# A change to a kernel

A Trainium2 kernel in raw Bass. Each change is traced through the code before it is run; then its result is given, and at the end why.

## The inputs

From the reference program:

~~~python
kernel_name = 'mk_hybrid_d1_jaxref_r8_ac2b22'
~~~

The reference program's inputs, by name, type and shape:

~~~text
L0_attn_a_x: float32 [4, 512, 128]
L0_attn_a_norm_weight: float32 [128]
L0_attn_a_w_qkv: float32 [384, 128]
L0_attn_a_temperature: float32 [8, 1, 1]
L0_attn_a_w_out: float32 [128, 128]
L0_attn_b_W_qkv: float32 [128, 384]
L0_attn_b_b_qkv: float32 [384]
L0_attn_b_W_proj: float32 [128, 128]
L0_attn_b_b_proj: float32 [128]
L0_ffn_router_w: float32 [8, 128]
L0_ffn_actor_w1: float32 [50, 128]
L0_ffn_actor_b1: float32 [50]
L0_ffn_actor_w2: float32 [6, 50]
L0_ffn_actor_b2: float32 [6]
L0_ffn_gate_w: float32 [8, 336, 128]
L0_ffn_up_w: float32 [8, 336, 128]
L0_ffn_down_w: float32 [8, 128, 336]
~~~

## The kernel

This version passes the check below. Parts that the changes do not touch are left out, as marked.

~~~python
from contextlib import ExitStack
import concourse.bass as bass
from concourse import mybir
F32 = mybir.dt.float32
F32R = mybir.dt.float32r
BF16 = mybir.dt.bfloat16
ALU = mybir.AluOpType
ACT = mybir.ActivationFunctionType
AX_X = mybir.AxisListType.X
P = 128
NB = 4
T = 512
NT = T // P
D = 128
H, DH = 8, 16
E, I, CH = 8, 336, 21
KMAX, AH = 6, 50
LN_EPS, RMS_EPS = 1e-5, 1e-6
B_SCALE = 8 ** -0.5 / 10
X10, X25, X85, X95 = (-2.1972245773362196, -1.0986122886681098, 1.7346010553881064, 2.9444389791664403)
AFTER_POOL = 1.6
DVE_NORMS = 3
NSL, NT2 = 2, 16
WCH = 3
WCOLS = WCH * P
NPIECES = 3 * CH // WCH
NEG = -1e30
C_QKV, C_OUT, C_BPROJ, C_ROUTER, C_BQKV, C_ACTOR = 0, 384, 512, 640, 648, 1032
C_ALL = C_ACTOR + P
PRELUDE = [("stats", "A", 0), ("warm", 0), ("xn", "A", 0), ("ag", 0), ("xT", "A", 0), ("ar", 0), ("wph", 0), ("wph", 1),
# ... lines 31 to 34 left out
WARM = (12, 2, 4, 7, 10)
A_STEPS = [(0, "stats"), (1, "xn"), (4, "ag"), (4, "xT"), (5, "ar"), (7, "asim"), (8, "ass"), (9, "ascale"),
# ... lines 37 to 44 left out
ROUTED_LATE = (0, 1, 2)
B_STEPS = [(0, "stats"), (2, "xn"), (4, "xT"), (5, "xl"), (7, "bqk", 0), (8, "bqk", 1), (8, "bqkl", 0),
# ... lines 47 to 53 left out
F_STEPS = [(0, "stats"), (1, "xn"), (4, "xT"), (5, "xl"), (6, "route"), (7, "rexp"), (7, "inner", 0),
           (10, "inner", 1), (9, "rsum"), (12, "rrank"), (12, "tanh"), (13, "gelu"), (15, "act"),
           (15, "actk"), (18, "sbc")]
A_STARTS = (6, 24)
B_STARTS = (29, 48, 67, 90)
M_START = 7
SHIFTS = 1
F_AHEAD = 22
TURNS = dict(xT=1, wv=1, ag=1, ar=1, asim=1, asT=1, am=1, am2=1, y=1, route=2, act=1, sbc=1, yT=1,
             bqk=1, bv=1, bs=1, bpT=1, bo=1, wbT=1, wvp=1, bvp=1)
FREED_BY = dict(asim="ascale", asT="amax", act="actk")
POOL_COST = dict(wp=1.2, um=1.4, stats=1.4, ass=.8, bqkl=1.4, actk=1.1, inner=1)
COST = dict(stats=(0, 0, 1.2), xn=(0, 1.2, 0), xT=(.4, .5, 0), xl=(0, 0, .6), ag=(.9, .3, 0), ar=(.5, .4, .4),
# ... lines 67 to 72 left out
DEBT = 0.1
def thread(kind, b, steps, start):
    norm = ("stats", "xn", "xT", "xl")
    return [start, [(s[0], (s[1], kind, b) if s[1] in norm else (s[1], b) + s[2:])
                    for s in steps], 0]
# ... lines 78 to 145 left out
    def products(k, most):
        for _ in range(most):
            j = len(um_end)
            if ("uk", j) in done and ("sbc", j // CH) in done and pool_free[0] < k + 1:
                add(("um", j))
                um_end.append(pool_free[0])
            if downs[0] < len(um_end) and um_end[downs[0]] + AFTER_POOL <= k:
                add(("down", downs[0]))
                downs[0] += 1
# ... lines 155 to 189 left out
    assert not any(th[1] for th in threads)
# ... lines 191 to 195 left out
def build(nc, x_d, small_d, gate_d, up_d, down_d, w2_d, cols_d, rows_d, out_d):
    steps, norm_no = plan()
    turn_of = {}
# ... lines 199 to 204 left out
    split_no = {s[1:]: i for i, s in enumerate(s for s in steps if s[0] == "xT" and s[1] != "A")}
# ... lines 206 to 208 left out
    with ExitStack() as ctx:
        base = (nc.sbuf_base + 63) // 64 * 64
        cursor = [base]
        def sb(name, shape, dt=F32):
            size = 1
            for n in shape[1:]:
                size *= n
            size = (size * (2 if dt == BF16 else 4) + 31) // 32 * 32
            t = nc.alloc_sbuf_tensor_at(name, shape, dt, offset=cursor[0])
            cursor[0] += size
            return t
        X = sb("X", [P, NB * NT, D])
        WGh, WGl = (sb(n, [P, CH, P], F32R) for n in ("WGh", "WGl"))
        WUh, WUl = (sb(n, [P, CH, P], F32R) for n in ("WUh", "WUl"))
        WD = sb("WD", [P, CH, P])
        raw = sb("raw", [P, C_ALL])
        SWh, SWl = (sb(n, [P, C_ALL - C_BQKV], F32R) for n in ("SWh", "SWl"))
        ident = sb("ident", [P, P])
# ... lines 227 to 232 left out
        ones = sb("ones", [P, 1])
# ... lines 234 to 236 left out
        xhF = [sb(f"xhF{i}", [P, T], F32R) for i in range(2)]
        xlF = [sb(f"xlF{i}", [P, T], F32R) for i in range(2)]
        xns = [sb(f"xn{i}", [P, NT, D]) for i in range(2)]
# ... lines 240 to 259 left out
        YT = sb("YT", [P, T])
# ... lines 261 to 263 left out
        xaT = [sb(f"xaT{i}", [P, T]) for i in range(2)]
        gram, wvT, wo, mix, mixw = (sb(n, [P, P]) for n in ("gram", "wvT", "wo", "mix", "mixw"))
        gw, qsq = sb("gw", [P, 2, P]), sb("qsq", [P, 2, P])
        ss, rs = (sb(n, [P, 2]) for n in ("ss", "rs"))
# ... lines 268 to 278 left out
        PT = sb("PT", [P, NT, T])
# ... lines 280 to 286 left out
        bank = [ctx.enter_context(nc.psum_tensor(f"bank{i}", [P, 512], F32)) for i in range(8)]
        OACC = bank[7]
        def sem(name):
            return ctx.enter_context(nc.semaphore(name))
# ... lines 291 to 294 left out
        consts_ready = sem("consts_ready")
# ... lines 296 to 298 left out
        bq_ready = sem("bq_ready")
        wn_ready = sem("wn_ready")
        swh_ready, swl_ready = sem("swh_ready"), sem("swl_ready")
        wh_ready, wl_dve, wl_pool = sem("wh_ready"), sem("wl_dve"), sem("wl_pool")
        stats_ready, rstd_ready, xn_ready, xh_ready = (sem(n) for n in ("stats_ready", "rstd_ready", "xn_ready", "xh_ready"))
        xn_act = sem("xn_act")
        m_full = [sem(f"m_full{i}") for i in range(3)]
        m_free = [sem(f"m_free{i}") for i in range(3)]
        gw_ready, sums_ready, norms_ready, simx_ready, aexp_done, ari_ready, wo_ready = (
            sem(n) for n in ("gw_ready", "sums_ready", "norms_ready", "simx_ready", "aexp_done", "ari_ready", "wo_ready"))
        exp8_ready, factor_ready, inner_ready, th_ready, g_ready, sx_ready = (
            sem(n) for n in ("exp8_ready", "factor_ready", "inner_ready", "th_ready", "g_ready", "sx_ready"))
        pr_ready, chosen_ready = sem("pr_ready"), sem("chosen_ready")
        pe_sub = sem("pe_sub")
        g_full, silu_done, u_full, t2_done, a_done = (sem(n) for n in ("g_full", "silu_done", "u_full", "t2_done", "a_done"))
# ... lines 314 to 318 left out
        stored = sem("stored")
        def m_bank(t):
            return bank[4 + t % 3]
        def wait_full(eng, t):
            eng.wait_ge(m_full[t % 3], t // 3 + 1)
        def wait_free(eng, t):
            eng.wait_ge(m_free[t % 3], t // 3 + 1)
        def wait_xn(eng, seq):
            if seq < DVE_NORMS:
                eng.wait_ge(xn_ready, seq + 1)
            else:
                eng.wait_ge(xn_act, seq - DVE_NORMS + 1)
        def n_free(t):
            return m_free[t % 3]
        def piece_of(j):
            hi, lo = ((WGh, WGl), (WUh, WUl))[j % 3]
            at = slice(j // 3 * WCOLS, j // 3 * WCOLS + WCOLS)
            return (w[:, :, :].rearrange("p c n -> p (c n)")[:, at] for w in (hi, lo))
        block = ctx.enter_context(nc.Block())
        @block.sync
        def _(sp):
            xv = x_d.rearrange("b (i p) c -> p b i c", p=P)
            sp.dma_start(X[:, 0:NT, :], xv[:, 0]).then_inc(x_loaded[0], 16)
            sp.dma_start(raw[:, 0:C_OUT], small_d[:, 0:C_OUT]).then_inc(qkv_loaded, 16)
            sp.dma_start(cols[:, :], cols_d).then_inc(qkv_loaded, 16)
            for j in range(2):
                sp.dma_start(stage[j][:, :], (gate_d, up_d)[j][:, 0:WCOLS]).then_inc(stage_loaded[j], 16)
            sp.dma_start(raw[:, C_OUT:C_ALL], small_d[:, C_OUT:C_ALL]).then_inc(small_loaded, 16)
            sp.dma_start(X[:, NT:2 * NT, :], xv[:, 1]).then_inc(x_loaded[1], 16)
            sp.dma_start(rows[:, :], rows_d.partition_broadcast(P)).then_inc(rows_loaded, 16)
            sp.dma_start(w2[:, 0:KMAX], w2_d).then_inc(rows_loaded, 16)
            for j in range(2, NPIECES):
                at = j // 3 * WCOLS
                to = WD[:, j // 3 * WCH:j // 3 * WCH + WCH, :].rearrange("p c n -> p (c n)") if j % 3 == 2 else stage[j][:, :]
                sp.dma_start(to, (gate_d, up_d, down_d)[j % 3][:, at:at + WCOLS]).then_inc(stage_loaded[j], 16)
                if j in (8, 9):
                    b = j - 6
# ... lines 356 to 362 left out
        def _(pool):
            did = [0]
            def chain(ins):
                did[0] += 1
                ins.then_inc(pool_did, 1)
                pool.wait_ge(pool_did, did[0])
            def head_mask():
                for e in range(H):
                    own = hmask[:, e * DH:e * DH + DH]
                    chain(pool.memset(own, 0.0))
                    chain(pool.affine_select(out=own, in_=own, compare_op=ALU.is_ge, fill=NEG, base=-e * DH,
                                             pattern=[[0, DH]], channel_multiplier=1))
                    r = pool.affine_select(out=own, in_=own, compare_op=ALU.is_ge, fill=NEG, base=e * DH + DH - 1,
                                           pattern=[[0, DH]], channel_multiplier=-1)
                r.then_inc(consts_ready, 1)
            chain(pool.memset(ident[:, :], 0.0))
            chain(pool.affine_select(out=ident[:, :], in_=ident[:, :], compare_op=ALU.not_equal, fill=1.0,
                                     base=0, pattern=[[-1, P]], channel_multiplier=1))
            pool.memset(ones[:, :], 1.0)
            pool.memset(nhalf[:, :], -0.5).then_inc(consts_ready, 1)
            for s in steps:
                kind = s[0]
                if kind == "stats":
                    _, what, b = s
                    seq = norm_no[what, b]
                    if seq == 0:
                        pool.wait_ge(consts_ready, 1)
                    pool.wait_ge(stats_ready, seq + 1)
                    mv, rt, rstd = mvs[seq % 2], rts[seq % 2], rstds[seq % 2]
# ... lines 392 to 397 left out
                    r = pool.tensor_tensor(rstd[:, :], rt[:, :], nhalf[:, :], ALU.pow)
                    if seq >= DVE_NORMS:
                        chain(r)
                        r = pool.tensor_tensor(nmrs[seq % 2][:, :], nms[seq % 2][:, :], rstd[:, :], ALU.mult)
                    r.then_inc(rstd_ready, 1)
                    if seq == 0:
                        head_mask()
                if kind == "ass":
                    b = s[1]
                    pool.wait_ge(sums_ready, b + 1)
                    if b:
                        wait_free(pool, turn_of["asT", b - 1])
                    pool.tensor_tensor(rs[:, :], ss[:, :], nhalf[:, 0:2], ALU.pow).then_inc(norms_ready, 1)
                if kind == "bqkl":
                    _, b, j = s
                    wait_free(pool, turn_of["bqk", b, j])
                    full, hi, lo = ((qF, qh, ql), (kF, kh, kl))[j]
                    pool.tensor_tensor(lo[:, :], full[:, :], hi[:, :].bitcast(F32), ALU.subtract).then_inc(qkl_ready, 1)
                if kind == "actk":
                    n = s[1]
# ... lines 418 to 420 left out
                    pool.tensor_tensor(sx[:, :, :, :], rk[:, :, :].unsqueeze(3).to_broadcast([P, NT, E, P // E]),
                                       pr[:, :, :].unsqueeze(3).to_broadcast([P, NT, E, P // E]), ALU.mult).then_inc(sx_ready, 1)
                if kind == "inner" and s[2] == 0:
                    wait_free(pool, turn_of["route", s[1]] + 1)
                    pool.tensor_scalar(hq[:, :], hq[:, :], 0.044715, 1.0, ALU.mult, ALU.add).then_inc(factor_ready, 1)
                if kind == "inner" and s[2] == 1:
                    pool.wait_ge(factor_ready, s[1] + 1)
                    pool.tensor_tensor(hq[:, :], hq[:, :], xa[:, :], ALU.mult).then_inc(inner_ready, 1)
                if kind == "wp":
                    j = s[1]
                    pool.wait_ge(wh_ready, 2 * (j // 3) + j % 3 + 1)
                    hi, lo = piece_of(j)
                    pool.tensor_tensor(lo, stage[j][:, :], hi.bitcast(F32), ALU.subtract).then_inc(wl_pool, 1)
                if kind == "um":
                    k = s[1]
# ... lines 436 to 441 left out
                    else:
                        pool.wait_ge(silu_done, k + 1)
                        by = sl[k % NSL]
                    pool.tensor_tensor(t2[k % NT2][:, :], t2[k % NT2][:, :], by[:, :], ALU.mult).then_inc(a_done, 1)
        @block.scalar
        def _(act):
            act.wait_ge(qkv_loaded, 32)
            act.activation(etemp[:, :], cols[:, 5:6], ACT.Exp).then_inc(etemp_ready, 1)
            for s in steps:
# ... lines 451 to 457 left out
                        r = act.activation(xns[seq % 2][:, i, :], X[:, NT * (b % NB) + i, :], ACT.Identity,
                                           bias=nmrs[seq % 2][:, i:i + 1], scale=rstds[seq % 2][:, i:i + 1])
                    r.then_inc(xn_act, 1)
                if kind == "xT":
                    _, what, b = s
                    t = turn_of[s]
                    wait_full(act, t)
                    if what == "A":
                        if b >= 2:
                            wait_full(act, turn_of["y", b - 2])
                        act.activation(xaT[b % 2][:, :], m_bank(t)[:, :], ACT.Copy).then_inc(n_free(t), 1)
                        continue
                    if what == "F" and b >= 2:
                        act.wait_ge(u_full, CH * (b - 1))
                    if what == "B" and b:
                        wait_full(act, turn_of["bv", b - 1])
                    dst = xhF[b % 2] if what == "F" else xhS
                    act.activation(dst[:, :], m_bank(t)[:, :], ACT.Copy).then_inc(xh_ready, 1)
                if kind == "wv":
                    t = turn_of[s]
                    wait_full(act, t)
                    act.activation(wvT[:, :], m_bank(t)[:, 0:P], ACT.Copy).then_inc(n_free(t), 1)
                if kind == "ag":
                    b = s[1]
                    t = turn_of[s]
                    if b:
                        wait_full(act, turn_of["ar", b - 1])
                    wait_full(act, t)
                    act.activation(gram[:, :], m_bank(t)[:, 0:P], ACT.Copy).then_inc(n_free(t), 1)
                if kind == "ar":
                    b = s[1]
                    t = turn_of[s]
                    if b:
                        wait_full(act, turn_of["asim", b - 1])
                    wait_full(act, t)
                    act.activation(gw[:, :, :].rearrange("p r c -> p (r c)"), m_bank(t)[:, 0:2 * P], ACT.Copy).then_inc(gw_ready, 1)
                if kind == "aexp":
                    b = s[1]
                    act.wait_ge(simx_ready, b + 1)
                    if b:
                        wait_full(act, turn_of["am", b - 1])
                    act.activation(attn[:, :], sim[:, :], ACT.Exp, bias=amx[:, 0:1], accum_out=ars[:, 0:1])\
                       .then_inc(aexp_done, 1)
                if kind == "am":
# ... lines 502 to 505 left out
                    wait_full(act, t)
                    act.activation(mix[:, :], m_bank(t)[:, 0:P], ACT.Copy).then_inc(n_free(t), 1)
                if kind == "am2":
                    b = s[1]
# ... lines 510 to 512 left out
                    wait_full(act, t)
                    act.activation(mixw[:, :], m_bank(t)[:, 0:P], ACT.Copy).then_inc(n_free(t), 1)
                if kind == "swh":
                    act.wait_ge(small_loaded, 16)
                    act.activation(SWh[:, 0:2 * P], raw[:, C_BQKV:C_BQKV + 2 * P], ACT.Copy)
                    act.activation(SWh[:, 3 * P:4 * P], raw[:, C_ACTOR:C_ALL], ACT.Copy)
                    act.activation(router[:, 0:E], raw[:, C_ROUTER:C_ROUTER + E], ACT.Copy).then_inc(swh_ready, 1)
                    act.activation(bq[:, :], cols[:, 1:2], ACT.Copy, scale=B_SCALE).then_inc(bq_ready, 1)
                if kind in ("wp", "wph") and s[1] % 3 != 2:
                    j = s[1]
                    act.wait_ge(stage_loaded[j], 16)
                    hi, _lo = piece_of(j)
                    act.activation(hi, stage[j ][:, :], ACT.Copy).then_inc(wh_ready, 1)
                if kind == "rexp":
                    act.wait_ge(pe_sub, s[1] + 1)
                    act.activation(pe_[:, :, :], pe_[:, :, :], ACT.Exp).then_inc(exp8_ready, 1)
                if kind == "route":
# ... lines 530 to 535 left out
                    act.activation(hq[:, :], m_bank(t + 1)[0:AH, :], ACT.Square, bias=cols[0:AH, 4:5])\
                       .then_inc(n_free(t + 1), 1)
                if kind == "tanh":
                    n = s[1]
# ... lines 540 to 582 left out
                if kind == "bpT":
# ... lines 584 to 586 left out
                    if b:
                        wait_full(act, turn_of["bo", b - 1, 0])
                    act.activation(PT[:, j, :], m_bank(t)[:, :], ACT.Copy).then_inc(n_free(t), 1)
                if kind == "wbT":
                    t = turn_of[s]
                    wait_full(act, t)
                    act.activation(wbT[:, :], m_bank(t)[:, 0:P], ACT.Copy).then_inc(n_free(t), 1)
                if kind == "wvp":
                    t = turn_of[s]
                    wait_full(act, t)
                    act.activation(wvp[:, :], m_bank(t)[:, 0:P], ACT.Copy).then_inc(n_free(t), 1)
                    wait_free(act, t)
                    act.activation(SWh[:, 2 * P:3 * P], wvp[:, :], ACT.Copy).then_inc(wvph_ready, 1)
        @block.vector
        def _(dve):
            did = [0]
            def chain(ins):
                did[0] += 1
                ins.then_inc(dve_did, 1)
                dve.wait_ge(dve_did, did[0])
# ... lines 607 to 613 left out
            for s in steps:
                kind = s[0]
                if kind == "stats":
                    _, what, b = s
                    q = b % NB
                    seq = norm_no[what, b]
                    src = wrote[what, b]
                    if src is None:
                        dve.wait_ge(x_loaded[q], 16)
                    else:
                        wait_free(dve, turn_of[src])
                    mv = mvs[seq % 2]
                    if seq:
                        dve.wait_ge(stats_ready, seq)
                    if seq >= 2:
                        dve.wait_ge(rstd_ready, seq - 1)
                    for i in range(NT):
                        r = dve.bn_stats(bst[:, i, :], X[:, NT * q + i, :])
                    chain(r)
                    for i in range(NT):
                        r = dve.bn_aggr(mv[:, i, :], bst[:, i, :])
                    r.then_inc(stats_ready, 1)
                if kind == "xn" and norm_no[s[1:]] < DVE_NORMS:
                    _, what, b = s
                    q = b % NB
                    seq = norm_no[what, b]
                    mv, rstd, xn = mvs[seq % 2], rstds[seq % 2], xns[seq % 2]
                    if seq >= 2:
                        wait_full(dve, xT_turn[seq - 2])
                    dve.wait_ge(rstd_ready, seq + 1)
                    for i in range(NT):
                        r = dve.tensor_scalar(xn[:, i, :], X[:, NT * q + i, :], mv[:, i, 0:1], rstd[:, i:i + 1],
                                              ALU.subtract, ALU.mult)
                    r.then_inc(xn_ready, 1)
                    if seq == 0:
                        dve.wait_ge(qkv_loaded, 32)
                        dve.tensor_scalar(raw[:, 0:384], raw[:, 0:384], cols[:, 0:1], None, ALU.mult).then_inc(wn_ready, 1)
                if kind == "swl":
                    dve.wait_ge(swh_ready, 1)
                    dve.tensor_tensor(router[:, E:2 * E], raw[:, C_ROUTER:C_ROUTER + E], router[:, 0:E].bitcast(F32), ALU.subtract)
                    dve.tensor_tensor(SWl[:, 0:2 * P], raw[:, C_BQKV:C_BQKV + 2 * P], SWh[:, 0:2 * P].bitcast(F32), ALU.subtract)
                    dve.tensor_tensor(SWl[:, 3 * P:4 * P], raw[:, C_ACTOR:C_ALL], SWh[:, 3 * P:4 * P].bitcast(F32),
                                      ALU.subtract).then_inc(swl_ready, 1)
                if kind == "xl":
                    _, what, b = s
                    t = turn_of["xT", what, b]
                    dst, hi = (xlF[b % 2], xhF[b % 2]) if what == "F" else (xlS, xhS)
                    dve.wait_ge(xh_ready, split_no[what, b] + 1)
                    if what == "B" and b:
                        wait_full(dve, turn_of["bv", b - 1])
                    dve.tensor_tensor(dst[:, :], m_bank(t)[:, :], hi[:, :].bitcast(F32), ALU.subtract).then_inc(n_free(t), 1)
                if kind == "wpl":
                    j = s[1]
                    dve.wait_ge(wh_ready, 2 * (j // 3) + j % 3 + 1)
                    hi, lo = piece_of(j)
                    dve.tensor_tensor(lo, stage[j ][:, :], hi.bitcast(F32), ALU.subtract).then_inc(wl_dve, 1)
                if kind == "ar":
                    b = s[1]
                    t = turn_of[s]
                    if b == 0:
                        dve.wait_ge(wn_ready, 1)
                    else:
                        wait_full(dve, turn_of["asim", b - 1])
                    dve.wait_ge(gw_ready, b + 1)
                    dve.tensor_tensor(qsq[:, :, :].rearrange("p r c -> p (r c)"), m_bank(t)[:, 0:2 * P],
                                      raw[:, C_QKV:C_QKV + 2 * P], ALU.mult).then_inc(n_free(t), 1)
                if kind == "ass":
                    b = s[1]
                    t = turn_of["asim", b]
                    wait_full(dve, t)
                    if b:
                        dve.wait_ge(norms_ready, b)
                    dve.tensor_scalar(ss[:, :], m_bank(t)[:, P:P + 2], 1e-24, None, ALU.max).then_inc(sums_ready, 1)
                if kind == "ascale":
                    b = s[1]
                    t = turn_of["asim", b]
                    dve.wait_ge(norms_ready, b + 1)
                    if b == 0:
                        dve.wait_ge(etemp_ready, 1)
                    dve.tensor_tensor(qn[:, :], rs[:, 1:2], etemp[:, 0:1], ALU.mult)
                    dve.tensor_scalar(simT[:, :], m_bank(t)[:, 0:P], rs[:, 0:1], None, ALU.mult).then_inc(n_free(t), 1)
                if kind == "amax":
                    b = s[1]
                    t = turn_of["asT", b]
                    if b == 0:
                        dve.wait_ge(consts_ready, 2)
                    else:
                        dve.wait_ge(aexp_done, b)
                    wait_full(dve, t)
                    dve.scalar_tensor_tensor(sim[:, :], m_bank(t)[:, 0:P], qn[:, 0:1], hmask[:, :], ALU.mult, ALU.add)\
                       .then_inc(n_free(t), 1)
                    wait_free(dve, t)
                    dve.tensor_reduce(amx[:, 0:1], sim[:, :], AX_X, ALU.max, negate=True).then_inc(simx_ready, 1)
                if kind == "awo":
                    b = s[1]
# ... lines 709 to 713 left out
                    dve.reciprocal(ari[:, :], ars[:, :]).then_inc(ari_ready, 1)
                    dve.wait_ge(ari_ready, b + 1)
                    dve.tensor_scalar(wo[:, :], raw[:, C_OUT:C_OUT + P], ari[:, 0:1], None, ALU.mult).then_inc(wo_ready, 1)
                if kind in ("y", "yT"):
                    t = turn_of[s]
                    q = s[1] % NB
                    wait_full(dve, t)
                    xs = X[:, NT * q:NT * q + NT, :].rearrange("p i d -> p (i d)")
                    dve.tensor_tensor(xs, m_bank(t)[:, :], xs, ALU.add).then_inc(n_free(t), 1)
                if kind == "route":
                    n = s[1]
                    t = turn_of[s]
                    wait_full(dve, t)
                    parts = m_bank(t)[:, 0:NT * 3 * E].rearrange("p (i r e) -> p i e r", r=3, e=E)
                    dve.tensor_reduce(logits[:, :, :], parts, AX_X, ALU.add).then_inc(n_free(t), 1)
                    wait_free(dve, t)
                    chain(dve.tensor_reduce(p4[:, 0], logits[:, :, :], AX_X, ALU.max))
                    dve.tensor_tensor(pe_[:, :, :], logits[:, :, :], p4[:, 0].unsqueeze(2).to_broadcast([P, NT, E]),
                                      ALU.subtract).then_inc(pe_sub, 1)
                if kind == "rsum":
                    n = s[1]
# ... lines 735 to 751 left out
                if kind == "gelu":
                    n = s[1]
                    dve.wait_ge(th_ready, n + 1)
                    dve.scalar_tensor_tensor(hq[:, :], hq[:, :], 1.0, xa[:, :], ALU.add, ALU.mult).then_inc(g_ready, 1)
                if kind == "actk":
                    n = s[1]
# ... lines 758 to 805 left out
                if kind == "bsp":
# ... lines 807 to 822 left out
                    if part == 3:
# ... lines 824 to 826 left out
                        dve.tensor_tensor_reduce(Sb[:, i, :], jumps[:, :], x_, 2.0, -3e38, ALU.mult, ALU.max, bmp[:, i:i + 1])\
                           .then_inc(n_free(t), 1)
                        wait_free(dve, t)
                        dve.tensor_scalar(bmx[:, i:i + 1], bmp[:, i:i + 1], -1.0, None, ALU.mult).then_inc(sp_ready, 1)
                if kind == "bpT" and s[2] == 0:
                    dve.wait_ge(bexp_done, NT * (s[1] + 1))
                    dve.reciprocal(bri[:, :], brs[:, :])
                if kind == "byx":
# ... lines 835 to 843 left out
                    xs = X[:, NT * b:NT * b + NT, :]
                    dve.tensor_tensor(xs, xs, bt[:, :, :], ALU.add).then_inc(n_free(t), 1)
        @block.tensor
        def _(pe):
            def turn(t):
                if t >= 3:
                    wait_free(pe, t - 3)
                return m_bank(t)
            def three(out, lh, ll, rh, rl, start=True, stop=True):
                pe.matmul(out, lh, rh, start=start, stop=False)
                pe.matmul(out, lh, rl, start=False, stop=False)
                return pe.matmul(out, ll, rh, start=False, stop=stop)
            def swide(c, n):
                return SWh[:, c - C_BQKV:c - C_BQKV + n], SWl[:, c - C_BQKV:c - C_BQKV + n]
            pe.wait_ge(consts_ready, 1)
            for s in steps:
                kind = s[0]
                if kind == "warm":
                    for _ in range(WARM[s[1]]):
                        pe.matmul(OACC[:, 0:P], ident[:, :], ident[:, :], start=True, stop=True)
                if kind == "xT":
                    _, what, b = s
                    t = turn_of[s]
                    wait_xn(pe, norm_no[what, b])
                    xn = xns[norm_no[what, b] % 2]
                    m = turn(t)
                    for i in range(NT):
                        r = pe.transpose(m[:, i * P:i * P + P], xn[:, i, :], ident[:, :])
                    r.then_inc(m_full[t % 3], 1)
                if kind == "wv":
                    t = turn_of[s]
                    pe.wait_ge(wn_ready, 1)
                    pe.transpose(turn(t)[:, 0:P], raw[:, C_QKV + 256:C_QKV + 384], ident[:, :]).then_inc(m_full[t % 3], 1)
                if kind == "ag":
                    b = s[1]
                    t = turn_of[s]
                    wait_xn(pe, norm_no["A", b])
                    xn = xns[norm_no["A", b] % 2]
                    m = turn(t)
                    for i in range(NT):
                        r = pe.matmul(m[:, 0:P], xn[:, i, :], xn[:, i, :], start=(i == 0), stop=(i == NT - 1))
                    r.then_inc(m_full[t % 3], 1)
                if kind == "ar":
                    b = s[1]
                    t = turn_of[s]
                    if b == 0:
                        pe.wait_ge(wn_ready, 1)
                    wait_free(pe, turn_of["ag", b])
                    pe.matmul(turn(t)[:, 0:2 * P], gram[:, :], raw[:, C_QKV:C_QKV + 2 * P], start=True, stop=True)\
                      .then_inc(m_full[t % 3], 1)
                if kind == "asim":
                    b = s[1]
                    t = turn_of[s]
                    m = turn(t)
                    wait_free(pe, turn_of["ar", b])
                    pe.matmul(m[:, 0:P], raw[:, C_QKV + P:C_QKV + 2 * P], gw[:, 0, :], start=True, stop=True)
                    for j in range(2):
                        r = pe.matmul(m[:, P + j:P + j + 1], qsq[:, 1 - j, :], ones[:, :], start=True, stop=True)
                    r.then_inc(m_full[t % 3], 1)
                if kind == "asT":
                    b = s[1]
                    t = turn_of[s]
                    wait_free(pe, turn_of["asim", b])
                    pe.transpose(turn(t)[:, 0:P], simT[:, :], ident[:, :]).then_inc(m_full[t % 3], 1)
                if kind == "am":
                    b = s[1]
                    t = turn_of[s]
                    pe.wait_ge(aexp_done, b + 1)
                    pe.wait_ge(wo_ready, b + 1)
                    pe.matmul(turn(t)[:, 0:P], attn[:, :], wo[:, :], start=True, stop=True).then_inc(m_full[t % 3], 1)
                if kind == "am2":
                    b = s[1]
# ... lines 916 to 918 left out
                    wait_free(pe, turn_of["am", b])
                    pe.matmul(turn(t)[:, 0:P], wvT[:, :], mix[:, :], start=True, stop=True).then_inc(m_full[t % 3], 1)
                if kind == "y":
                    b = s[1]
                    t = turn_of[s]
                    wait_free(pe, turn_of["am2", b])
                    wait_free(pe, turn_of["xT", "A", b])
                    m = turn(t)
                    for i in range(NT):
                        a = slice(i * P, i * P + P)
                        r = pe.matmul(m[:, a], xaT[b % 2][:, a], mixw[:, :], start=True, stop=True)
                    r.then_inc(m_full[t % 3], 1)
                if kind == "route":
                    n = s[1]
                    t = turn_of[s]
                    if n == 0:
                        pe.wait_ge(swl_ready, 1)
                    wait_free(pe, turn_of["xT", "F", n])
                    xh, xl = xhF[n % 2], xlF[n % 2]
                    m = turn(t)
                    for i in range(NT):
                        a, o = slice(i * P, i * P + P), 3 * E * i
                        pe.matmul(m[:, o:o + 2 * E], xh[:, a], router[:, :], start=True, stop=True)
                        r = pe.matmul(m[:, o + 2 * E:o + 3 * E], xl[:, a], router[:, 0:E], start=True, stop=True)
                    r.then_inc(m_full[t % 3], 1)
                    m = turn(t + 1)
                    wh, wl = swide(C_ACTOR, P)
                    three(m[:, :], wh, wl, xh[:, :], xl[:, :]).then_inc(m_full[(t + 1) % 3], 1)
                if kind == "act":
                    n = s[1]
# ... lines 949 to 953 left out
                    for i in range(NT):
                        r = pe.matmul(m[:, 8 * i:8 * i + KMAX], hq[:, i * P:i * P + P], w2[:, 0:KMAX], start=True, stop=True)
                    r.then_inc(m_full[t % 3], 1)
                if kind == "sbc":
                    n = s[1]
# ... lines 959 to 961 left out
                    for i in range(NT):
                        r = pe.transpose(m[:, i * P:i * P + P], sx[:, i, :, :].rearrange("p e r -> p (e r)"), ident[:, :])
                    r.then_inc(m_full[t % 3], 1)
                if kind == "gu":
                    k = s[1]
                    n, c = k // CH, k % CH
                    if k < CH and c % WCH == 0:
                        pe.wait_ge(wl_pool if c else wl_dve, 2 * (c // WCH) if c else 2)
                    if c == 0:
                        wait_free(pe, turn_of["xT", "F", n])
                    xh, xl = xhF[n % 2][:, :], xlF[n % 2][:, :]
                    if k >= 2:
                        pe.wait_ge(silu_done, k - 1)
                    three(bank[k % 2][:, :], WGh[:, c, :], WGl[:, c, :], xh, xl).then_inc(g_full, 1)
                    if k >= 2:
                        pe.wait_ge(t2_done, k - 1)
                    three(bank[2 + k % 2][:, :], WUh[:, c, :], WUl[:, c, :], xh, xl).then_inc(u_full, 1)
                if kind == "down":
                    k = s[1]
                    n, c = k // CH, k % CH
# ... lines 982 to 988 left out
                if kind == "yT":
# ... lines 990 to 993 left out
                    for i in range(NT):
                        r = pe.transpose(m[:, i * P:i * P + P], YT[:, i * P:i * P + P], ident[:, :])
                    r.then_inc(m_full[t % 3], 1)
                if kind == "bqk":
                    _, b, j = s
                    t = turn_of[s]
                    wait_free(pe, turn_of["xT", "B", b])
                    wh, wl = swide(C_BQKV + P * j, P)
                    three(turn(t)[:, :], wh, wl, xhS[:, :], xlS[:, :]).then_inc(m_full[t % 3], 1)
                if kind == "bv":
                    b = s[1]
# ... lines 1005 to 1009 left out
                    for i in range(NT):
                        a = slice(i * P, i * P + P)
                        r = three(m[:, a], xhS[:, a], xlS[:, a], wh, wl)
                    r.then_inc(m_full[t % 3], 1)
                if kind == "bs":
                    _, b, i = s
# ... lines 1016 to 1053 left out
def kernel(L0_attn_a_x, L0_attn_a_norm_weight, L0_attn_a_w_qkv, L0_attn_a_temperature, L0_attn_a_w_out,
# ... lines 1055 to 1077 left out
    def hidden_cols(w):
        return np.ascontiguousarray(a(w).reshape(E, CH, 16, D).transpose(3, 1, 0, 2).reshape(D, CH * P))
# ... lines 1080 to 1090 left out
    args = [nc.dram_tensor(f"in_{n}", v.shape, F32, kind="ExternalInput").ap() for n, v in arrays.items()]
    args.append(nc.dram_tensor("out", arrays["x"].shape, F32, kind="ExternalOutput").ap())
# ... lines 1093 to 1096 left out
~~~

## The check

Each version is built for the chip and then run in the instruction-level simulator with its race detector on. The run must end, and the outputs must be finite and agree with the reference within bounds. A version can fail by a data race, a semaphore race, a deadlock, NaN or inf, wrong values, a read of memory that it has not written, or a refusal by the build. The simulator fills memory that was never written with NaN and refuses most reads of bytes that still belong to an earlier tile.

## Change 1, to the kernel above

~~~diff
--- before.py
+++ after.py
@@ -302,6 +302,9 @@
         wh_ready, wl_dve, wl_pool = sem("wh_ready"), sem("wl_dve"), sem("wl_pool")
         stats_ready, rstd_ready, xn_ready, xh_ready = (sem(n) for n in ("stats_ready", "rstd_ready", "xn_ready", "xh_ready"))
         xn_act = sem("xn_act")
+        half_full, xh_half = sem("half_full"), sem("xh_half")
+        qsq_ready, squares_full = sem("qsq_ready"), sem("squares_full")
+        y0_tile, x0_tile = sem("y0_tile"), sem("x0_tile")
         m_full = [sem(f"m_full{i}") for i in range(3)]
         m_free = [sem(f"m_free{i}") for i in range(3)]
         gw_ready, sums_ready, norms_ready, simx_ready, aexp_done, ari_ready, wo_ready = (
@@ -323,9 +326,9 @@
             eng.wait_ge(m_full[t % 3], t // 3 + 1)
         def wait_free(eng, t):
             eng.wait_ge(m_free[t % 3], t // 3 + 1)
-        def wait_xn(eng, seq):
+        def wait_xn(eng, seq, tile=NT - 1):
             if seq < DVE_NORMS:
-                eng.wait_ge(xn_ready, seq + 1)
+                eng.wait_ge(xn_ready, NT * seq + tile + 1)
             else:
                 eng.wait_ge(xn_act, seq - DVE_NORMS + 1)
         def n_free(t):
@@ -366,20 +369,21 @@
                 did[0] += 1
                 ins.then_inc(pool_did, 1)
                 pool.wait_ge(pool_did, did[0])
-            def head_mask():
-                for e in range(H):
+            def head_mask(heads):
+                for e in heads:
                     own = hmask[:, e * DH:e * DH + DH]
                     chain(pool.memset(own, 0.0))
                     chain(pool.affine_select(out=own, in_=own, compare_op=ALU.is_ge, fill=NEG, base=-e * DH,
                                              pattern=[[0, DH]], channel_multiplier=1))
                     r = pool.affine_select(out=own, in_=own, compare_op=ALU.is_ge, fill=NEG, base=e * DH + DH - 1,
                                            pattern=[[0, DH]], channel_multiplier=-1)
-                r.then_inc(consts_ready, 1)
+                return r
             chain(pool.memset(ident[:, :], 0.0))
             chain(pool.affine_select(out=ident[:, :], in_=ident[:, :], compare_op=ALU.not_equal, fill=1.0,
                                      base=0, pattern=[[-1, P]], channel_multiplier=1))
             pool.memset(ones[:, :], 1.0)
             pool.memset(nhalf[:, :], -0.5).then_inc(consts_ready, 1)
+            head_mask(range(H // 2))
             for s in steps:
                 kind = s[0]
                 if kind == "stats":
@@ -401,7 +405,7 @@
                         r = pool.tensor_tensor(nmrs[seq % 2][:, :], nms[seq % 2][:, :], rstd[:, :], ALU.mult)
                     r.then_inc(rstd_ready, 1)
                     if seq == 0:
-                        head_mask()
+                        head_mask(range(H // 2, H)).then_inc(consts_ready, 1)
                 if kind == "ass":
                     b = s[1]
                     pool.wait_ge(sums_ready, b + 1)
@@ -461,6 +465,9 @@
                 if kind == "xT":
                     _, what, b = s
                     t = turn_of[s]
+                    if (what, b) == ("F", 0):
+                        act.wait_ge(half_full, 1)
+                        act.activation(xhF[0][:, 0:T // 2], m_bank(t)[:, 0:T // 2], ACT.Copy).then_inc(xh_half, 1)
                     wait_full(act, t)
                     if what == "A":
                         if b >= 2:
@@ -472,6 +479,10 @@
                     if what == "B" and b:
                         wait_full(act, turn_of["bv", b - 1])
                     dst = xhF[b % 2] if what == "F" else xhS
+                    if (what, b) == ("F", 0):
+                        a = slice(T // 2, T)
+                        act.activation(dst[:, a], m_bank(t)[:, a], ACT.Copy).then_inc(xh_ready, 1)
+                        continue
                     act.activation(dst[:, :], m_bank(t)[:, :], ACT.Copy).then_inc(xh_ready, 1)
                 if kind == "wv":
                     t = turn_of[s]
@@ -490,7 +501,11 @@
                     if b:
                         wait_full(act, turn_of["asim", b - 1])
                     wait_full(act, t)
-                    act.activation(gw[:, :, :].rearrange("p r c -> p (r c)"), m_bank(t)[:, 0:2 * P], ACT.Copy).then_inc(gw_ready, 1)
+                    r = act.activation(gw[:, :, :].rearrange("p r c -> p (r c)"), m_bank(t)[:, 0:2 * P], ACT.Copy)
+                    if b == 0:
+                        r.then_inc(n_free(t), 1)
+                    else:
+                        r.then_inc(gw_ready, 1)
                 if kind == "aexp":
                     b = s[1]
                     act.wait_ge(simx_ready, b + 1)
@@ -620,7 +635,7 @@
                     src = wrote[what, b]
                     if src is None:
                         dve.wait_ge(x_loaded[q], 16)
-                    else:
+                    elif (what, b) != ("F", 0):
                         wait_free(dve, turn_of[src])
                     mv = mvs[seq % 2]
                     if seq:
@@ -628,6 +643,11 @@
                     if seq >= 2:
                         dve.wait_ge(rstd_ready, seq - 1)
                     for i in range(NT):
+                        if (what, b) == ("F", 0):
+                            if i < NT - 1:
+                                dve.wait_ge(x0_tile, i + 1)
+                            else:
+                                wait_free(dve, turn_of[src])
                         r = dve.bn_stats(bst[:, i, :], X[:, NT * q + i, :])
                     chain(r)
                     for i in range(NT):
@@ -642,9 +662,8 @@
                         wait_full(dve, xT_turn[seq - 2])
                     dve.wait_ge(rstd_ready, seq + 1)
                     for i in range(NT):
-                        r = dve.tensor_scalar(xn[:, i, :], X[:, NT * q + i, :], mv[:, i, 0:1], rstd[:, i:i + 1],
-                                              ALU.subtract, ALU.mult)
-                    r.then_inc(xn_ready, 1)
+                        dve.tensor_scalar(xn[:, i, :], X[:, NT * q + i, :], mv[:, i, 0:1], rstd[:, i:i + 1],
+                                          ALU.subtract, ALU.mult).then_inc(xn_ready, 1)
                     if seq == 0:
                         dve.wait_ge(qkv_loaded, 32)
                         dve.tensor_scalar(raw[:, 0:384], raw[:, 0:384], cols[:, 0:1], None, ALU.mult).then_inc(wn_ready, 1)
@@ -658,6 +677,14 @@
                     _, what, b = s
                     t = turn_of["xT", what, b]
                     dst, hi = (xlF[b % 2], xhF[b % 2]) if what == "F" else (xlS, xhS)
+                    if (what, b) == ("F", 0):
+                        a = slice(0, T // 2)
+                        dve.wait_ge(xh_half, 1)
+                        dve.tensor_tensor(dst[:, a], m_bank(t)[:, a], hi[:, a].bitcast(F32), ALU.subtract)
+                        a = slice(T // 2, T)
+                        dve.wait_ge(xh_ready, split_no["F", 0] + 1)
+                        dve.tensor_tensor(dst[:, a], m_bank(t)[:, a], hi[:, a].bitcast(F32), ALU.subtract).then_inc(n_free(t), 1)
+                        continue
                     dve.wait_ge(xh_ready, split_no[what, b] + 1)
                     if what == "B" and b:
                         wait_full(dve, turn_of["bv", b - 1])
@@ -672,21 +699,27 @@
                     t = turn_of[s]
                     if b == 0:
                         dve.wait_ge(wn_ready, 1)
+                        wait_full(dve, t)
                     else:
                         wait_full(dve, turn_of["asim", b - 1])
-                    dve.wait_ge(gw_ready, b + 1)
-                    dve.tensor_tensor(qsq[:, :, :].rearrange("p r c -> p (r c)"), m_bank(t)[:, 0:2 * P],
-                                      raw[:, C_QKV:C_QKV + 2 * P], ALU.mult).then_inc(n_free(t), 1)
+                        dve.wait_ge(gw_ready, b)
+                    r = dve.tensor_tensor(qsq[:, :, :].rearrange("p r c -> p (r c)"), m_bank(t)[:, 0:2 * P],
+                                          raw[:, C_QKV:C_QKV + 2 * P], ALU.mult)
+                    if b == 0:
+                        r.then_inc(qsq_ready, 1)
+                    else:
+                        r.then_inc(n_free(t), 1)
                 if kind == "ass":
                     b = s[1]
                     t = turn_of["asim", b]
-                    wait_full(dve, t)
+                    dve.wait_ge(squares_full, b + 1)
                     if b:
                         dve.wait_ge(norms_ready, b)
                     dve.tensor_scalar(ss[:, :], m_bank(t)[:, P:P + 2], 1e-24, None, ALU.max).then_inc(sums_ready, 1)
                 if kind == "ascale":
                     b = s[1]
                     t = turn_of["asim", b]
+                    wait_full(dve, t)
                     dve.wait_ge(norms_ready, b + 1)
                     if b == 0:
                         dve.wait_ge(etemp_ready, 1)
@@ -717,6 +750,17 @@
                 if kind in ("y", "yT"):
                     t = turn_of[s]
                     q = s[1] % NB
+                    if s == ("y", 0):
+                        for i in range(NT):
+                            if i < NT - 1:
+                                dve.wait_ge(y0_tile, i + 1)
+                            else:
+                                wait_full(dve, t)
+                            r = dve.tensor_tensor(X[:, i, :], m_bank(t)[:, i * P:i * P + P], X[:, i, :], ALU.add)
+                            if i < NT - 1:
+                                r.then_inc(x0_tile, 1)
+                        r.then_inc(n_free(t), 1)
+                        continue
                     wait_full(dve, t)
                     xs = X[:, NT * q:NT * q + NT, :].rearrange("p i d -> p (i d)")
                     dve.tensor_tensor(xs, m_bank(t)[:, :], xs, ALU.add).then_inc(n_free(t), 1)
@@ -864,11 +908,15 @@
                 if kind == "xT":
                     _, what, b = s
                     t = turn_of[s]
-                    wait_xn(pe, norm_no[what, b])
-                    xn = xns[norm_no[what, b] % 2]
+                    seq = norm_no[what, b]
+                    xn = xns[seq % 2]
                     m = turn(t)
                     for i in range(NT):
+                        if i == 0 or seq < DVE_NORMS:
+                            wait_xn(pe, seq, i if seq < DVE_NORMS else NT - 1)
                         r = pe.transpose(m[:, i * P:i * P + P], xn[:, i, :], ident[:, :])
+                        if (what, b, i) == ("F", 0, NT // 2 - 1):
+                            r.then_inc(half_full, 1)
                     r.then_inc(m_full[t % 3], 1)
                 if kind == "wv":
                     t = turn_of[s]
@@ -877,10 +925,12 @@
                 if kind == "ag":
                     b = s[1]
                     t = turn_of[s]
-                    wait_xn(pe, norm_no["A", b])
-                    xn = xns[norm_no["A", b] % 2]
+                    seq = norm_no["A", b]
+                    xn = xns[seq % 2]
                     m = turn(t)
                     for i in range(NT):
+                        if i == 0 or seq < DVE_NORMS:
+                            wait_xn(pe, seq, i if seq < DVE_NORMS else NT - 1)
                         r = pe.matmul(m[:, 0:P], xn[:, i, :], xn[:, i, :], start=(i == 0), stop=(i == NT - 1))
                     r.then_inc(m_full[t % 3], 1)
                 if kind == "ar":
@@ -895,11 +945,15 @@
                     b = s[1]
                     t = turn_of[s]
                     m = turn(t)
+                    if b == 0:
+                        assert t == turn_of["ar", 0] + 1
+                        pe.wait_ge(qsq_ready, 1)
                     wait_free(pe, turn_of["ar", b])
-                    pe.matmul(m[:, 0:P], raw[:, C_QKV + P:C_QKV + 2 * P], gw[:, 0, :], start=True, stop=True)
                     for j in range(2):
                         r = pe.matmul(m[:, P + j:P + j + 1], qsq[:, 1 - j, :], ones[:, :], start=True, stop=True)
-                    r.then_inc(m_full[t % 3], 1)
+                    r.then_inc(squares_full, 1)
+                    pe.matmul(m[:, 0:P], raw[:, C_QKV + P:C_QKV + 2 * P], gw[:, 0, :], start=True, stop=True)\
+                      .then_inc(m_full[t % 3], 1)
                 if kind == "asT":
                     b = s[1]
                     t = turn_of[s]
@@ -927,6 +981,8 @@
                     for i in range(NT):
                         a = slice(i * P, i * P + P)
                         r = pe.matmul(m[:, a], xaT[b % 2][:, a], mixw[:, :], start=True, stop=True)
+                        if b == 0 and i < NT - 1:
+                            r.then_inc(y0_tile, 1)
                     r.then_inc(m_full[t % 3], 1)
                 if kind == "route":
                     n = s[1]
@@ -967,12 +1023,20 @@
                     n, c = k // CH, k % CH
                     if k < CH and c % WCH == 0:
                         pe.wait_ge(wl_pool if c else wl_dve, 2 * (c // WCH) if c else 2)
+                    if k == 0:
+                        pe.wait_ge(xh_ready, split_no["F", 0] + 1)
+                        pe.matmul(bank[0][:, :], WGh[:, 0, :], xhF[0][:, :], start=True, stop=False)
+                        pe.matmul(bank[0][:, :], WGl[:, 0, :], xhF[0][:, :], start=False, stop=False)
                     if c == 0:
                         wait_free(pe, turn_of["xT", "F", n])
                     xh, xl = xhF[n % 2][:, :], xlF[n % 2][:, :]
                     if k >= 2:
                         pe.wait_ge(silu_done, k - 1)
-                    three(bank[k % 2][:, :], WGh[:, c, :], WGl[:, c, :], xh, xl).then_inc(g_full, 1)
+                    if k == 0:
+                        r = pe.matmul(bank[0][:, :], WGh[:, 0, :], xl, start=False, stop=True)
+                    else:
+                        r = three(bank[k % 2][:, :], WGh[:, c, :], WGl[:, c, :], xh, xl)
+                    r.then_inc(g_full, 1)
                     if k >= 2:
                         pe.wait_ge(t2_done, k - 1)
                     three(bank[2 + k % 2][:, :], WUh[:, c, :], WUl[:, c, :], xh, xl).then_inc(u_full, 1)
~~~

### Trace

1. The hunks, in diff order.
 - Six new semaphores: `half_full`, `xh_half`, `qsq_ready`, `squares_full`, `y0_tile`, `x0_tile`.
 - `wait_xn` takes a tile. Its threshold on `xn_ready` becomes `NT * seq + tile + 1`.
 - `head_mask` is split in two (`hmask`, `consts_ready`).
 - ACT `xT` for ("F", 0) copies in halves into `xhF[0]`.
 - ACT `ar` 0 increments `n_free(t)` in place of `gw_ready`.
 - DVE `stats` for ("F", 0) waits per tile on `x0_tile`.
 - DVE `xn` increments `xn_ready` per tile.
 - DVE `xl` for ("F", 0) subtracts in halves into `xlF[0]`.
 - DVE `ar` 0 runs beside ACT and increments `qsq_ready`.
 - `ass` waits on `squares_full`; `ascale` gains `wait_full`.
 - DVE `y` 0 adds per tile.
 - PE `xT` and `ag` wait per tile, `asim` puts the squares first, `y` 0 increments `y0_tile`, and `gu` 0 starts before `xlF[0]` exists.

2. `xn_ready`. Norms 0, 1 and 2 run on DVE, four increments each, so the values run 1..4, 5..8, 9..12. PE for seq 0, tile 0 waits for 1; seq 1, tile 2 waits for 4+2+1 = 7; seq 2, tile 3 waits for 12. Every threshold equals the count at which that tile is written. For seq 3 onward PE waits once at i == 0 on `xn_act` >= seq - 2, as before. The slot reuse guard `wait_full(dve, xT_turn[seq - 2])` is unchanged, and the printed prelude places ("ag", 0) before ("xT", "A", 0) on PE, so the transposes' completion covers the earlier matmuls. The Trainium skill's TensorE page says matmuls complete in program order.

3. `head_mask`. Heads 0..3 run before the step loop, heads 4..7 after norm 0. The last `affine_select` of head 3 has no increment of its own. Is it covered? Head 4's memset is chained afterwards and the final select carries the increment, the same form as between heads inside the old loop. The GPSIMD warning concerns one core reading partitions that another core wrote. Each select reads and writes its own partitions, and the heads are disjoint column ranges. `consts_ready` reaches 1 after `nhalf` and 2 after head 7. `amax` 0 waits for 2, so it sees the whole mask.

4. xT for F 0. PE transposes tiles 0 and 1, increments `half_full` on i == 1, then goes on with tiles 2 and 3. ACT waits for `half_full` >= 1 and copies columns 0..255, then `wait_full`, then copies 256..511 with `xh_ready`. The bytes are disjoint and each half is written before it is read. `xhF[0]` has no earlier printed user. DVE waits for `xh_half` and subtracts columns 0..255, then waits for `xh_ready` and subtracts the rest, with one `n_free`. Is the bank count still one per turn? Yes: ACT's branch leaves through `continue` after `xh_ready`, and DVE's after one `n_free(t)`.

5. The same place by bank. ACT can read columns 0..255 while PE writes columns 256..511 of the same bank and quadrants; DVE and ACT may then read it together. The Trainium skill's PSUM page says that on silicon two engines on one bank × quadrant collide even at disjoint columns. The printed code holds no ordering between these accesses. Whether the race detector judges by bank or by overlapping bytes is not shown, so this remains open as a risk. By bytes, no write overlaps another engine's access.

6. `ar` 0. PE fills turn t; ACT copies 256 columns to `gw` and increments `m_free`; DVE after `wait_full` and `wn_ready` writes `qsq` and increments `qsq_ready`. Both only read the bank. Can PE overwrite it at turn t+3 while DVE still reads? `asim` 0 is asserted to be turn t+1 and waits for `qsq_ready` >= 1, which precedes turn t+3 on PE. The DVE read is therefore finished. `m_free` gets exactly one increment for t, from ACT.

7. `gw_ready` now counts only b >= 1: after `ar` 1 it is 1. DVE at b = 1 waits for `gw_ready` >= 1, at b = 2 for 2. The counts agree. PE takes `gw` through `wait_free(pe, turn_of["ar", b])`: for b = 0 that is ACT's own increment, for later b it is DVE's, which follows `gw_ready`.

8. `asim`. The squares go to columns 128 and 129, with `squares_full` b+1; then columns 0..127 with `m_full`. Each matmul is a complete group with start=True. The later start clears bits, not data, so the squares keep their values. `ass` waits for `squares_full` >= b+1 before reading them; `ascale` gained `wait_full` before reading columns 0..127. `qsq` and `gw` reuse still waits on `asim`'s `m_full`, the last matmul. `ss` reuse is held by `norms_ready` >= b. `ass` may read while PE writes other columns of the bank, on every b: the same open question as step 5.

9. `y` 0. PE increments `y0_tile` to 1, 2, 3 and then `m_full`. DVE waits for 1, 2, 3 and then `wait_full`. Tile i reads bank columns 128i..128i+127 and updates `X[:, i, :]`; the old q = 0 view had the same layout. `x0_tile` reaches 3 and `n_free` is incremented once. `stats` for F 0 waits for `x0_tile` 1, 2, 3 and for the last tile `wait_free(dve, turn_of[src])`. For that `src` must be ("y", 0). The lines that set `wrote` are left out, but F 0 follows the attention output of batch 0, and a different source would not fit the printed `y` path. DVE reaches `stats` after `y` in its own stream, so the waits cannot block what satisfies them.

10. `gu` 0. PE waits for `wl_dve` >= 2, then `xh_ready` >= split_no + 1, and multiplies WGh·xh (start) and WGl·xh into bank 0. Does `xh_ready` cover the first half? ACT is strict FIFO and the half with `xh_ready` is issued after the first; `swh` also relies on one increment behind several copies. After `wait_free` of xT F 0, which DVE's last subtract increments, PE adds WGh·xl with stop. These are the three products of `three`, in another order. No other printed matmul touches bank 0 in between. The up product is unchanged, and `g_full` gets one increment.

11. Deadlock. Moving `turn(t)` ahead of `wait_xn` only reorders two waits that both had to pass. PE's `qsq_ready` wait needs DVE `ar` 0, which needs PE's earlier `m_full` and `wn_ready`; `wn_ready` comes after norm 0 on DVE. `half_full` needs only PE's first two transposes. No cycle appears.

12. Weighing. Every new count, slot reuse and value closes by bytes. The one risk is overlapping engine access to one PSUM bank at disjoint columns (xT F 0, `asim`, `y` 0), or read beside read (`ar` 0, `xl` F 0). If the detector goes by bank, that would be met first, as a data race. The riskiest access by bytes is DVE's read of `ar` 0's bank after ACT has freed it, and `pe.wait_ge(qsq_ready, 1)` with the assert closes it. The forecast is a pass, with the bank question as its main doubt.

Verdict before the run: it passes the check (chance of passing: 72 in 100).

### Result

The version failed with a data race.

~~~text
PsumBankConflict: PSUM bank conflict (core 0): Activation READ(bank6) and the earlier DVE READ(bank6) both use PSUM bank 6, partitions 0-31, and nothing orders them: the earlier instruction is DVE instruction #35 and engine Activation is only synchronized with DVE instructions through #34.
Prior Instruction I-1961 : DVE TensorTensor wait:S[m_full2]>=1 out=[dt.float32@qsq_132_set:[[256, 128], [1, 256]]] in=[dt.float32@bank6_set:[[512, 128], [1, 256]], dt.float32@raw_55_set:[[1160, 128], [1, 256]]] op=AluOpType.mult  update:S[qsq_ready]++1
Current Instruction I-973 : ACT Activation wait:S[m_full2]>=1 out=[dt.float32@gw_131_set:[[256, 128], [1, 256]]] in=[dt.float32@bank6_set:[[512, 128], [1, 256]], 0, 1, 0] func=ActivationFunctionType.Copy  update:S[m_free2]++1
  Fil
~~~

## Trying a fix

Step 12 names this risk, read beside read in `ar` 0: DVE's I-1961 (#35) and Activation's I-973 both wait only for `m_full2` and read bank6; Activation knows DVE through #34. The message is cut at "Fil". `xT` F 0, `asim` and `y` 0 share the slip.

~~~diff
--- before.py
+++ after.py
@@ -482,5 +482,5 @@
                     if (what, b) == ("F", 0):
                         a = slice(T // 2, T)
-                        act.activation(dst[:, a], m_bank(t)[:, a], ACT.Copy).then_inc(xh_ready, 1)
+                        act.activation(dst[:, a], bank[3][:, a], ACT.Copy).then_inc(xh_ready, 1)
                         continue
                     act.activation(dst[:, :], m_bank(t)[:, :], ACT.Copy).then_inc(xh_ready, 1)
@@ -502,4 +502,6 @@
                         wait_full(act, turn_of["asim", b - 1])
                     wait_full(act, t)
+                    if b == 0:
+                        act.wait_ge(qsq_ready, 1)
                     r = act.activation(gw[:, :, :].rearrange("p r c -> p (r c)"), m_bank(t)[:, 0:2 * P], ACT.Copy)
                     if b == 0:
@@ -684,5 +686,5 @@
                         a = slice(T // 2, T)
                         dve.wait_ge(xh_ready, split_no["F", 0] + 1)
-                        dve.tensor_tensor(dst[:, a], m_bank(t)[:, a], hi[:, a].bitcast(F32), ALU.subtract).then_inc(n_free(t), 1)
+                        dve.tensor_tensor(dst[:, a], bank[3][:, a], hi[:, a].bitcast(F32), ALU.subtract).then_inc(n_free(t), 1)
                         continue
                     dve.wait_ge(xh_ready, split_no[what, b] + 1)
@@ -714,7 +716,10 @@
                     t = turn_of["asim", b]
                     dve.wait_ge(squares_full, b + 1)
+                    sq = m_bank(t) if b else bank[1]
+                    if b:
+                        wait_full(dve, t)
                     if b:
                         dve.wait_ge(norms_ready, b)
-                    dve.tensor_scalar(ss[:, :], m_bank(t)[:, P:P + 2], 1e-24, None, ALU.max).then_inc(sums_ready, 1)
+                    dve.tensor_scalar(ss[:, :], sq[:, P:P + 2], 1e-24, None, ALU.max).then_inc(sums_ready, 1)
                 if kind == "ascale":
                     b = s[1]
@@ -757,5 +762,6 @@
                             else:
                                 wait_full(dve, t)
-                            r = dve.tensor_tensor(X[:, i, :], m_bank(t)[:, i * P:i * P + P], X[:, i, :], ALU.add)
+                            src = bank[i] if i < NT - 1 else m_bank(t)
+                            r = dve.tensor_tensor(X[:, i, :], src[:, i * P:i * P + P], X[:, i, :], ALU.add)
                             if i < NT - 1:
                                 r.then_inc(x0_tile, 1)
@@ -915,5 +921,6 @@
                         if i == 0 or seq < DVE_NORMS:
                             wait_xn(pe, seq, i if seq < DVE_NORMS else NT - 1)
-                        r = pe.transpose(m[:, i * P:i * P + P], xn[:, i, :], ident[:, :])
+                        to = bank[3] if (what, b) == ("F", 0) and i >= NT // 2 else m
+                        r = pe.transpose(to[:, i * P:i * P + P], xn[:, i, :], ident[:, :])
                         if (what, b, i) == ("F", 0, NT // 2 - 1):
                             r.then_inc(half_full, 1)
@@ -949,8 +956,12 @@
                         assert t == turn_of["ar", 0] + 1
                         pe.wait_ge(qsq_ready, 1)
-                    wait_free(pe, turn_of["ar", b])
+                    else:
+                        wait_free(pe, turn_of["ar", b])
+                    sq = m if b else bank[1]
                     for j in range(2):
-                        r = pe.matmul(m[:, P + j:P + j + 1], qsq[:, 1 - j, :], ones[:, :], start=True, stop=True)
+                        r = pe.matmul(sq[:, P + j:P + j + 1], qsq[:, 1 - j, :], ones[:, :], start=True, stop=True)
                     r.then_inc(squares_full, 1)
+                    if b == 0:
+                        wait_free(pe, turn_of["ar", b])
                     pe.matmul(m[:, 0:P], raw[:, C_QKV + P:C_QKV + 2 * P], gw[:, 0, :], start=True, stop=True)\
                       .then_inc(m_full[t % 3], 1)
@@ -981,5 +992,6 @@
                     for i in range(NT):
                         a = slice(i * P, i * P + P)
-                        r = pe.matmul(m[:, a], xaT[b % 2][:, a], mixw[:, :], start=True, stop=True)
+                        to = bank[i] if b == 0 and i < NT - 1 else m
+                        r = pe.matmul(to[:, a], xaT[b % 2][:, a], mixw[:, :], start=True, stop=True)
                         if b == 0 and i < NT - 1:
                             r.then_inc(y0_tile, 1)
~~~

`qsq_ready` orders DVE's read before Activation's. The early parts of `asim` 0, `y` 0 and `xT` F 0 get separate banks among 0 to 3, which `gu` needs only later; later `ass` steps wait for `m_full`. Counts stay unchanged. The new risk is a left-out user of those banks, or a left-out step order that differs from the trace's. Neither looks likely, so a pass is favoured. Chance of passing: 84 in 100.

The patched version passed the check.

The run confirms the patched version, not each hunk alone; it was not run on a chip. The patch cures the fault, giving up ACT's `ar` 0 copy beside DVE's multiply and, for b >= 1, `ass` beside the similarity matmul. The try says that both reads "wait only for `m_full2`", but DVE also waits for `wn_ready`. It says that the "early parts" get the separate banks, but in `xT` F 0 it is the later tiles, 2 and 3, that move to `bank[3]`. That left-out lines spare banks 0 to 3 was assumed.

## Why change 1 failed

The Trainium skill's PSUM page decides: no two of TensorE, ScalarE and VectorE may access one bank × quadrant at once, reads against reads and disjoint columns included. Before the change, ACT's `.then_inc(gw_ready, 1)` and `dve.wait_ge(gw_ready, b + 1)` put the reads in order. On a chip the results would be at risk whenever they overlap: the page measured `PSUM_COLLISION` and mostly wrong data for such readers. One event, `m_full2`, can release both, so they can overlap.

The trace in hindsight. Step 6 went wrong. It wrote "Both only read the bank" and went on to bank reuse, as if two reads needed no order. Step 5 had already cited the page's rule, but left open whether the detector "judges by bank or by overlapping bytes", and step 12, though it listed `ar` 0 as "read beside read", forecast a pass on bytes. The check's own wording did not name the granularity, but the page did. The removed `dve.wait_ge(gw_ready, b + 1)` was a hint too: DVE reads nothing from `gw`, so that wait ordered the two bank reads, and let DVE's `n_free(t)` stand for ACT's copy as well.

The other sites named in steps 5, 8 and 12 break the same rule; the message names only `ar` 0. The patched version has none of them. The second half of xT F 0 goes to `bank[3]`, the first three y 0 tiles to `bank[i]`, and the b == 0 squares to `bank[1]`. For later b, `ass` again waits for `m_full`, after both squares and similarity. In `ar` 0, ACT now waits for `qsq_ready`, so DVE reads first. Step 8 saw that `ass` may read while PE writes other columns of the bank, "on every b", but left the question open as step 5 did.

To carry over. When a change lets two of TensorE, ScalarE and VectorE reach the same bank and quadrant of PSUM, look for a wait that orders the two accesses, even if both only read or their columns are disjoint. A removed wait whose data the waiting engine never reads may have been that order.
